# Two-layer megakernel in hand-synchronised Bass: LoRA residual layer, on-chip sort of samples by expert, and gated expert MLP with resident split-precision weights

A Trainium2 kernel in raw Bass, reviewed for correctness before it was run.

## The reference

~~~python
import numpy as np
import jax
import jax.numpy as jnp
def _softmax(x, axis=-1):
    return jax.nn.softmax(x, axis=axis)
def _gelu(x):
    return jax.nn.gelu(x, approximate=True)
def _silu(x):
    return jax.nn.silu(x)
def _sigmoid(x):
    return jax.nn.sigmoid(x)
def _layernorm(x, axis=-1, eps=1e-05):
    m = jnp.mean(x, axis=axis, keepdims=True)
    v = jnp.var(x, axis=axis, keepdims=True)
    return (x - m) / jnp.sqrt(v + eps)
def _scatter_add(tgt, idx, src, axis=0):
    return tgt.at[idx].add(src)
def _segment_sum(src, seg, n):
    return jax.ops.segment_sum(src, seg, n)
kernel_name = 'mk_cond_resid_d2_seqx_r2_0ab7ac'
def setup_inputs(seed: int=0):
    np.random.seed(seed)
    _w = jnp.asarray
    def _rec_inputs():
        import jax
        import jax.numpy as jnp
        _rk = jax.random.key(seed)
        x = -0.0002071 + 1 * jax.random.normal(jax.random.fold_in(_rk, 1), (32, 128, 512), jnp.float32)
        _lenS = 128 - jax.random.randint(jax.random.fold_in(_rk, 7), (32,), 0, max(1, 128 // 4) + 1, jnp.int32)
        _lenS2 = 128 - jax.random.randint(jax.random.fold_in(_rk, 8), (32,), 0, max(1, 128 // 4) + 1, jnp.int32)
        cond_8 = jax.random.uniform(jax.random.fold_in(_rk, 11), (32, 8), jnp.float32, 0.0, 0.983423)
        return (x, cond_8)
    x, cond_8 = _rec_inputs()
    def _L0_cond_setup():
        import jax, jax.numpy as jnp
        import numpy as np
        R = 16
        ALPHA = 32.0
        SCALING = ALPHA / R
        key = jax.random.key(seed)
        ks = jax.random.split(key, 6)
        B, T, C, O, E = (16, 750, 512, 512, 8)
        x = jax.random.normal(ks[0], (B, T, C), dtype=jnp.float32)
        w = jax.random.uniform(ks[1], (B, E), dtype=jnp.float32)
        W_base = jax.random.normal(ks[2], (O, C), dtype=jnp.float32) * 0.02
        b_base = jax.random.normal(ks[3], (O,), dtype=jnp.float32) * 0.02
        As = jax.random.normal(ks[4], (E, R, C), dtype=jnp.float32) * 0.02
        Bs = jax.random.normal(ks[5], (E, O, R), dtype=jnp.float32) * 0.02
        return {'x': x, 'w': w, 'W_base': W_base, 'b_base': b_base, 'As': As, 'Bs': Bs}
    _L0_cond_all = _L0_cond_setup()
    _L0_cond_in = {k: v for k, v in _L0_cond_all.items() if k in ('W_base', 'b_base', 'As', 'Bs')}
    del _L0_cond_all
    def _L1_cond_setup():
        import jax, jax.numpy as jnp
        import numpy as np
        B, S, D = (16, 1024, 512)
        E, H = (8, 1024)
        key = jax.random.key(seed)
        ks = jax.random.split(key, 8)
        scale = 0.02
        x = jax.random.normal(ks[0], (B, S, D), dtype=jnp.float32)
        opcode_onehot = jax.random.uniform(ks[1], (B, E), dtype=jnp.float32)
        W_up = jax.random.normal(ks[2], (E, H, D), dtype=jnp.float32) * scale
        b_up = jnp.zeros((E, H), dtype=jnp.float32)
        W_gate = jax.random.normal(ks[3], (E, H, D), dtype=jnp.float32) * scale
        b_gate = jnp.zeros((E, H), dtype=jnp.float32)
        W_down = jax.random.normal(ks[4], (E, D, H), dtype=jnp.float32) * scale
        b_down = jnp.zeros((E, D), dtype=jnp.float32)
        return {'x': x, 'opcode_onehot': opcode_onehot, 'W_up': W_up, 'b_up': b_up, 'W_gate': W_gate, 'b_gate': b_gate, 'W_down': W_down, 'b_down': b_down}
    _L1_cond_all = _L1_cond_setup()
    _L1_cond_in = {k: v for k, v in _L1_cond_all.items() if k in ('W_up', 'b_up', 'W_gate', 'b_gate', 'W_down', 'b_down')}
    del _L1_cond_all
    return {'x': x, 'cond_8': cond_8, 'L0_cond_W_base': _L0_cond_in['W_base'], 'L0_cond_b_base': _L0_cond_in['b_base'], 'L0_cond_As': _L0_cond_in['As'], 'L0_cond_Bs': _L0_cond_in['Bs'], 'L1_cond_W_up': _L1_cond_in['W_up'], 'L1_cond_b_up': _L1_cond_in['b_up'], 'L1_cond_W_gate': _L1_cond_in['W_gate'], 'L1_cond_b_gate': _L1_cond_in['b_gate'], 'L1_cond_W_down': _L1_cond_in['W_down'], 'L1_cond_b_down': _L1_cond_in['b_down']}
def reference(x, cond_8, L0_cond_W_base, L0_cond_b_base, L0_cond_As, L0_cond_Bs, L1_cond_W_up, L1_cond_b_up, L1_cond_W_gate, L1_cond_b_gate, L1_cond_W_down, L1_cond_b_down):
    import jax
    import jax.numpy as jnp
    def _L0_cond_ref(x, w, W_base, b_base, As, Bs):
        import jax, jax.numpy as jnp
        import numpy as np
        R = 16
        ALPHA = 32.0
        SCALING = ALPHA / R
        out = jnp.einsum('btc,oc->bto', x, W_base) + b_base
        h = jnp.einsum('btc,erc->bter', x, As)
        lora = jnp.einsum('bter,eor,be->bto', h, Bs, w)
        return out + lora * SCALING
    def _L1_cond_ref(x, opcode_onehot, W_up, b_up, W_gate, b_gate, W_down, b_down):
        import jax, jax.numpy as jnp
        import numpy as np
        B, S, D = (16, 1024, 512)
        E, H = (8, 1024)
        expert = jnp.argmax(opcode_onehot, axis=-1)
        wu, bu = (W_up[expert], b_up[expert])
        wg, bg = (W_gate[expert], b_gate[expert])
        wd, bd = (W_down[expert], b_down[expert])
        up = jnp.einsum('bsd,bhd->bsh', x, wu) + bu[:, None, :]
        gate = jnp.einsum('bsd,bhd->bsh', x, wg) + bg[:, None, :]
        hidden = jax.nn.silu(up) * gate
        out = jnp.einsum('bsh,bdh->bsd', hidden, wd) + bd[:, None, :]
        return out
    x = x + _L0_cond_ref(x, cond_8, L0_cond_W_base, L0_cond_b_base, L0_cond_As, L0_cond_Bs)
    x = x + _L1_cond_ref(x, cond_8, L1_cond_W_up, L1_cond_b_up, L1_cond_W_gate, L1_cond_b_gate, L1_cond_W_down, L1_cond_b_down)
    return x
_drawn_inputs = setup_inputs
def setup_inputs(seed=0):
    import zlib
    import numpy as np
    out = dict(_drawn_inputs(seed))
    spreads = {'L1_cond_b_up': (0.0, 0.495), 'L1_cond_b_gate': (0.0, 0.506), 'L1_cond_b_down': (0.0, 0.1)}
    factors = {'L0_cond_b_base': 3.326}
    for name, (base, spread) in spreads.items():
        noise = np.random.default_rng([zlib.crc32(name.encode()), seed]).standard_normal(out[name].shape)
        drawn = base * np.exp(spread * noise) if base else spread * noise
        out[name] = jnp.asarray(drawn.astype(out[name].dtype))
    for name, factor in factors.items():
        out[name] = (out[name] * factor).astype(out[name].dtype)
    return out
~~~

## The kernel

A first version; none has passed the check yet.

The kernel computes both conditional residual layers in one program. Every fp32 operand is split into a float32r high and low part, and three matmuls per product recover near-fp32 accuracy. The vector engine sorts the 32 samples by argmax expert into a small table, so that each expert's weights are streamed and split once per run of equal experts. Five hand-written engine streams overlap weight loading, splitting, matmuls and evacuation, with counted semaphores ordering every buffer.

~~~python
from contextlib import ExitStack
import concourse.bass as bass
from concourse import mybir
F32 = mybir.dt.float32
F32R = mybir.dt.float32r
I32 = mybir.dt.int32
ACT = mybir.ActivationFunctionType
ALU = mybir.AluOpType
AX_X = mybir.AxisListType.X
P = 128
B, S, D = 32, 128, 512
E, H, R = 8, 1024, 16
KD = D // P
KH = H // P
N = 512
GS = N // S
G = B // GS
LORA_SCALE = 2.0
ER = E * R
L0C = ER + D
L0W = KD * L0C + D
BLOCKS = 2 * KD * (H // N) + KH
CH = 2 * N
CHUNKS = BLOCKS // 2
UG = 8
DN = CHUNKS - UG
RING = 6
RING0 = 4
BIAS = 5 * N
T_SAMPLE, T_CHANGED, T_RUN, T_EXPERT, T_RUNS, T_LEN = 0, 32, 64, 96, 104, 112
def program(nc, x_t, cond_row, cond_t, l0_w, l0_b, l1_w, l1_b, out):
    assert ER == P and S == P and G == 8 and CHUNKS == 12
    x1_dram = nc.dram_tensor("x1_scratch", (B, P, KD * S), F32, kind="Internal").ap()
    with ExitStack() as ctx:
        at = [(nc.sbuf_base + 31) // 32 * 32]
        def place(name, cols, dt=F32, offset=None, parts=P):
            if offset is None:
                offset = at[0]
                at[0] += (4 * cols + 31) // 32 * 32
            return nc.alloc_sbuf_tensor_at(name, [parts, cols], dt, offset=offset)
        def sem(name):
            return ctx.enter_context(nc.semaphore(name))
        def over(tensor_at, name, sizes, dt=F32):
            made = []
            for n, cols in enumerate(sizes):
                made.append(place(f"{name}{n}", cols, dt, offset=tensor_at))
                tensor_at += 4 * cols
            return made
        w_hi = place("w_hi", BLOCKS * N, F32R)
        w_lo_at = at[0]
        w_lo = place("w_lo", BLOCKS * N, F32R)
        raw = place("raw", RING * CH)
        bias_at = at[0]
        bias = place("bias", 2 * BIAS)
        ident = place("ident", P)
        lora_w = place("lora_w", B)
        base_b = place("base_b", KD)
        table = place("table", T_LEN, I32)
        token = place("token", 8)
        l0_hi = place("l0_hi", L0W, F32R)
        l0_lo = place("l0_lo", L0W, F32R)
        xg_at = at[0]
        xg = [place(f"xg{n}", GS * D) for n in range(2)]
        xs_at = at[0]
        x_hi = place("x_hi", GS * D, F32R)
        x_lo = place("x_lo", GS * D, F32R)
        hs_at = at[0]
        low = place("low", N)
        low_hi = place("low_hi", N, F32R)
        low_lo = place("low_lo", N, F32R)
        assert at[0] <= nc.sbuf_usable_end, (at[0], nc.sbuf_usable_end)
        l0_raw = place("l0_raw", L0W, offset=w_lo_at + 4 * (BLOCKS * N - L0W))
        wide = [place(f"wide{n}", B * B, offset=bias_at + 4 * (BIAS + n * B * B), parts=1) for n in range(2)]
        rows = place("rows", 13 * B, parts=1)
        rows_i = place("rows_i", 4 * B, I32, parts=1)
        assert at[0] <= nc.sbuf_usable_end, (at[0], nc.sbuf_usable_end)
        x1 = over(xg_at, "x1_", [D, D])
        pre, act_up, gate, resid = over(xg_at + 4 * 2 * D, "row_", [N, N, N, D])
        hidden = over(xg_at + 4 * (2 * D + 4 * N), "hidden", [N, N])
        x1_split = over(xs_at, "x1_split", [2 * D, 2 * D], F32R)
        hid_hi, hid_lo = over(xs_at + 4 * 4 * D, "hid_split", [H, H], F32R)
        result = over(hs_at, "result", [D, D])
        bank = [ctx.enter_context(nc.psum_tensor(f"bank{n}", [P, N], F32)) for n in range(8)]
        q_ps, t_ps, r_ps, d_ps = bank[0:4], bank[4:6], bank[6], bank[7]
        low_ps = bank[4]
        cond_loaded, lora_w_loaded, base_b_loaded = sem("cond_loaded"), sem("lora_w_loaded"), sem("base_b_loaded")
        l0_loaded = [sem(f"l0_loaded{n}") for n in range(KD + 1)]
        l0_hi_ready, l0_lo_ready = sem("l0_hi_ready"), sem("l0_lo_ready")
        iota_ready, ident_ready, table_step, table_ready = sem("iota_ready"), sem("ident_ready"), sem("table_step"), sem("table_ready")
        x_loaded = [sem(f"x_loaded{n}") for n in range(2)]
        x_hi_ready, x_lo_ready, x_used = sem("x_hi_ready"), sem("x_lo_ready"), sem("x_used")
        low_done, low_scaled, low_hi_ready, low_lo_ready = sem("low_done"), sem("low_scaled"), sem("low_hi_ready"), sem("low_lo_ready")
        base_done, x1_made = sem("base_done"), sem("x1_made")
        x1_stored = [sem(f"x1_stored{n}") for n in range(2)]
        raw_loaded = [sem(f"raw_loaded{n}") for n in range(RING)]
        bias_loaded = sem("bias_loaded")
        w_hi_ready, raw_free = sem("w_hi_ready"), sem("raw_free")
        ug_ready, ug_used, down_ready, down_used = sem("ug_ready"), sem("ug_used"), sem("down_ready"), sem("down_used")
        x1_loaded = [sem(f"x1_loaded{n}") for n in range(2)]
        x1_hi_ready, x1_lo_ready = sem("x1_hi_ready"), sem("x1_lo_ready")
        q_done, q_read, silu_ready, h_ready = sem("q_done"), sem("q_read"), sem("silu_ready"), sem("h_ready")
        t_done, hid_hi_ready, hid_lo_ready = sem("t_done"), sem("hid_hi_ready"), sem("hid_lo_ready")
        r_done, resid_ready, d_done, result_ready = sem("r_done"), sem("resid_ready"), sem("d_done"), sem("result_ready")
        stored = [sem(f"stored{n}") for n in range(2)]
        block = ctx.enter_context(nc.Block())
        def l0_piece(n):
            return slice(n * L0C, min((n + 1) * L0C, L0W))
        def xk(buf, k):
            return buf[:, :].rearrange("p (s k t) -> p s k t", s=GS, k=KD)[:, :, k, :]
        def chunk(buf, c):
            return buf[:, c * CH:(c + 1) * CH]
        def entry(eng, column, index, high):
            return eng.value_load(table[0:1, bass.ds(index + column, 1)], min_val=0, max_val=high)
        @block.sync
        def _(sp):
            sp.dma_start(l0_raw[:, l0_piece(0)], l0_w[:, l0_piece(0)]).then_inc(l0_loaded[0], 16)
            sp.dma_start(xg[0][:, :], x_t[0]).then_inc(x_loaded[0], 16)
            for n in range(1, KD + 1):
                sp.dma_start(l0_raw[:, l0_piece(n)], l0_w[:, l0_piece(n)]).then_inc(l0_loaded[n], 16)
            sp.dma_start(xg[1][:, :], x_t[1]).then_inc(x_loaded[1], 16)
            def load_chunk(run_expert, c, slot):
                sp.dma_start(chunk(raw, slot),
                             l1_w[bass.ds(run_expert, 1), :, c * CH:(c + 1) * CH].rearrange("a p n -> p (a n)"))\
                  .then_inc(raw_loaded[slot], 16)
            def load_bias(run_expert, offset):
                row = l1_b[bass.ds(run_expert, 1), :].to_broadcast([P, BIAS])
                sp.dma_start(bias[:, bass.ds(offset, BIAS)], row).then_inc(bias_loaded, 16)
            def load_x(g, n):
                sp.wait_ge(x1_stored[n], (g - n) * 8)
                sp.dma_start(xg[n][:, :], x_t[bass.ds(g, 1)].rearrange("a p n -> p (a n)")).then_inc(x_loaded[n], 16)
            sp.wait_ge(table_ready, 1)
            first = entry(sp, T_EXPERT, 0, E - 1)
            for c in range(RING0):
                load_chunk(first, c, c)
            load_bias(first, 0)
            load_x(2, 0)
            load_x(3, 1)
            for i in range(1, CHUNKS // RING0):
                for n in range(RING0):
                    c = RING0 * i + n
                    sp.wait_ge(raw_free, c - RING0 + 1)
                    load_chunk(first, c, n)
                load_x(2 * i + 2, 0)
                load_x(2 * i + 3, 1)
            runs = entry(sp, T_RUNS, 0, E)
            with sp.Fori(1, E) as r:
                with sp.If(runs > r):
                    expert = entry(sp, T_EXPERT, r, E - 1)
                    sp.wait_ge(raw_free, r * CHUNKS)
                    for c in range(RING):
                        load_chunk(expert, c, c)
                    sp.wait_ge(bias_loaded, r * 16)
                    load_bias(expert, (r % 2) * BIAS)
                    for c in range(RING, CHUNKS):
                        sp.wait_ge(raw_free, r * CHUNKS + c - RING + 1)
                        load_chunk(expert, c, c - RING)
        @block.gpsimd
        def _(pool):
            nc.gpsimd.iota(rows_i[0:1, 0:E], pattern=[[-1, E]], base=E, channel_multiplier=0).then_inc(iota_ready, 1)
            nc.gpsimd.iota(rows_i[0:1, B:2 * B], pattern=[[1, B]], base=0, channel_multiplier=0).then_inc(iota_ready, 1)
            nc.gpsimd.memset(ident[:, :], 0.0).then_inc(ident_ready, 1)
            pool.wait_ge(ident_ready, 1)
            nc.gpsimd.affine_select(out=ident[:, :], in_=ident[:, :], compare_op=ALU.not_equal, fill=1.0, base=0,
                                    pattern=[[-1, P]], channel_multiplier=1).then_inc(ident_ready, 1)
            with pool.Fori(0, CHUNKS // RING0) as i:
                for n in range(RING0):
                    pool.wait_ge(raw_loaded[n], i * 16 + 16)
                    nc.gpsimd.tensor_copy(w_hi[:, bass.ds(i * (RING0 * CH) + n * CH, CH)], chunk(raw, n)).then_inc(w_hi_ready, 1)
            def high(c, run):
                before = (CHUNKS // RING0 if c % RING < RING0 else 0) + c // RING - 1
                pool.wait_ge(raw_loaded[c % RING], run * 32 + 16 * before)
                nc.gpsimd.tensor_copy(chunk(w_hi, c), chunk(raw, c % RING)).then_inc(w_hi_ready, 1)
            def step(s, first=False, last=False):
                if not first:
                    changed = entry(pool, T_CHANGED, s, 1)
                    with pool.If(changed > 0):
                        run = entry(pool, T_RUN, s, E - 1)
                        for n in range(DN):
                            pool.wait_ge(down_used, s * DN + (n + 1 - DN))
                            high(UG + n, run)
                if not last:
                    changed = entry(pool, T_CHANGED, s + 1, 1)
                    with pool.If(changed > 0):
                        run = entry(pool, T_RUN, s + 1, E - 1)
                        for c in range(UG):
                            pool.wait_ge(ug_used, s * UG + (c + 1))
                            high(c, run)
            pool.wait_ge(table_ready, 1)
            step(0, first=True)
            with pool.Fori(1, B - 1) as s:
                step(s)
            step(B - 1, last=True)
        @block.scalar
        def _(act):
            act.dma_start(rows[0:1, 0:B * E], cond_row).then_inc(cond_loaded, 16)
            act.dma_start(lora_w[:, :], cond_t).then_inc(lora_w_loaded, 16)
            act.dma_start(base_b[:, :], l0_b).then_inc(base_b_loaded, 16)
            def x_high(g, n, k):
                nc.scalar.activation(xk(x_hi, k), xk(xg[n], k), ACT.Copy).then_inc(x_hi_ready, 1)
            def l0_high(n):
                act.wait_ge(l0_loaded[n], 16)
                nc.scalar.activation(l0_hi[:, l0_piece(n)], l0_raw[:, l0_piece(n)], ACT.Copy).then_inc(l0_hi_ready, 1)
            def next_x_high(g, n, k):
                if k == 0:
                    act.wait_ge(x_loaded[1 - n], (g + n) * 8 + 16)
                act.wait_ge(x_used, g * KD + (k + 1))
                x_high(g + 1, 1 - n, k)
            def group(g, n, last=False):
                if not last:
                    for k in range(KD - 1):
                        next_x_high(g, n, k)
                act.wait_ge(low_scaled, g + 1)
                nc.scalar.activation(low_hi[:, :], low[:, :], ACT.Copy).then_inc(low_hi_ready, 1)
                if not last:
                    next_x_high(g, n, KD - 1)
                act.wait_ge(x1_made, g * KD + KD)
                act.dma_start(x1_dram[bass.ds(g * GS, GS)].rearrange("s p n -> p s n"),
                              xg[n][:, :].rearrange("p (s n) -> p s n", s=GS)).then_inc(x1_stored[n], 16)
            l0_high(0)
            act.wait_ge(x_loaded[0], 16)
            x_high(0, 0, 0)
            for k in range(1, KD):
                l0_high(k)
                x_high(0, 0, k)
            l0_high(KD)
            group(0, 0)
            with act.Fori(0, (G - 2) // 2) as i:
                group(i * 2 + 1, 1)
                group(i * 2 + 2, 0)
            group(G - 1, 1, last=True)
            def load_x1(s, n):
                sample = entry(act, T_SAMPLE, s, B - 1)
                act.dma_start(x1[n][:, :], x1_dram[bass.ds(sample, 1)].rearrange("a p n -> p (a n)")).then_inc(x1_loaded[n], 16)
            def x1_high(s, n):
                act.wait_ge(x1_loaded[n], (s - n) * 8 + 16)
                nc.scalar.activation(x1_split[n][:, 0:D], x1[n][:, :], ACT.Copy).then_inc(x1_hi_ready, 1)
            def hidden_high(s, half):
                act.wait_ge(t_done, s * 2 + (half + 1))
                cols = slice(half * N, (half + 1) * N)
                nc.scalar.activation(hid_hi[:, cols], t_ps[half][:, :], ACT.Copy).then_inc(hid_hi_ready, 1)
            def silu(s, half, free):
                act.wait_ge(q_read, s * 4 + (2 * half + 1))
                if free:
                    act.wait_ge(h_ready, s * 2 + half)
                nc.scalar.activation(act_up[:, :], pre[:, :], ACT.Silu).then_inc(silu_ready, 1)
            def store(s, n):
                sample = entry(act, T_SAMPLE, s, B - 1)
                act.wait_ge(result_ready, s + 1)
                act.dma_start(out[bass.ds(sample, 1)].rearrange("a t d -> t (a d)"), result[n][:, :]).then_inc(stored[n], 16)
            def step(s, n, first=False, last=False):
                if not first:
                    hidden_high(s - 1, 1)
                silu(s, 0, not first)
                if not last:
                    if not first:
                        act.wait_ge(r_done, s)
                        act.wait_ge(ug_used, s * UG)
                    load_x1(s + 1, 1 - n)
                if not first:
                    store(s - 1, 1 - n)
                silu(s, 1, True)
                hidden_high(s, 0)
                if not last:
                    x1_high(s + 1, 1 - n)
            act.wait_ge(x1_stored[0], 16 * G // 2)
            act.wait_ge(x1_stored[1], 16 * G // 2)
            load_x1(0, 0)
            x1_high(0, 0)
            step(0, 0, first=True)
            step(1, 1)
            with act.Fori(1, B // 2 - 1) as i:
                step(i * 2, 0)
                step(i * 2 + 1, 1)
            step(B - 2, 0)
            step(B - 1, 1, last=True)
            hidden_high(B - 1, 1)
            store(B - 1, 1)
            act.wait_ge(stored[0], 16 * B // 2)
            act.wait_ge(stored[1], 16 * B // 2)
        @block.vector
        def _(dve):
            def sort_samples():
                done = [0]
                def then(instruction):
                    done[0] += 1
                    instruction.then_inc(table_step, 1)
                    dve.wait_ge(table_step, done[0])
                cond = rows[0:1, 0:B * E]
                row = lambda n: rows[0:1, (8 + n) * B:(9 + n) * B]
                square = lambda buf, a=B, b=B: buf[0:1, 0:a * b].rearrange("p (a b) -> p a b", a=a)
                outer = lambda r, a=B, b=B: r.unsqueeze(2).to_broadcast([1, a, b])
                inner = lambda r, a=B, b=B: r.unsqueeze(1).to_broadcast([1, a, b])
                spare, key, rank, index = row(0), row(1), row(2), row(3)
                down8 = row(4)[:, 0:E]
                dve.wait_ge(iota_ready, 2)
                dve.wait_ge(cond_loaded, 16)
                then(nc.vector.tensor_copy(down8, rows_i[0:1, 0:E]))
                then(nc.vector.tensor_copy(index, rows_i[0:1, B:2 * B]))
                cond3 = cond.rearrange("p (b e) -> p b e", b=B)
                then(nc.vector.tensor_reduce(spare, cond3, AX_X, ALU.max))
                then(nc.vector.tensor_tensor(square(wide[0], B, E), cond3, outer(spare, B, E), ALU.is_ge))
                then(nc.vector.tensor_tensor(square(wide[1], B, E), square(wide[0], B, E), inner(down8, B, E), ALU.mult))
                then(nc.vector.tensor_reduce(spare, square(wide[1], B, E), AX_X, ALU.max))
                then(nc.vector.tensor_scalar(key, spare, 1.0, -float(B), ALU.max, ALU.mult))
                then(nc.vector.scalar_tensor_tensor(key, key, float(B * E), index, ALU.add, ALU.add))
                then(nc.vector.tensor_tensor(square(wide[0]), inner(key), outer(key), ALU.is_lt))
                then(nc.vector.tensor_reduce(rank, square(wide[0]), AX_X, ALU.add))
                then(nc.vector.tensor_tensor(square(wide[0]), outer(index), inner(rank), ALU.is_equal))
                then(nc.vector.tensor_tensor(square(wide[1]), square(wide[0]), inner(key), ALU.mult))
                then(nc.vector.tensor_reduce(spare, square(wide[1]), AX_X, ALU.add))
                keys_i, experts_i = rows_i[0:1, 2 * B:3 * B], rows_i[0:1, 3 * B:4 * B]
                then(nc.vector.tensor_copy(keys_i, spare))
                then(nc.vector.tensor_single_scalar(table[0:1, T_SAMPLE:T_SAMPLE + B], keys_i, B - 1, ALU.bitwise_and))
                then(nc.vector.tensor_single_scalar(experts_i, keys_i, 5, ALU.arith_shift_right))
                expert, changed, run = key, rank, spare
                then(nc.vector.tensor_copy(expert, experts_i))
                then(nc.vector.memset(changed, 0.0))
                then(nc.vector.tensor_tensor(changed[:, 1:B], expert[:, 1:B], expert[:, 0:B - 1], ALU.not_equal))
                then(nc.vector.tensor_copy(table[0:1, T_CHANGED:T_CHANGED + B], changed))
                then(nc.vector.tensor_tensor(square(wide[0]), inner(index), outer(index), ALU.is_le))
                then(nc.vector.tensor_tensor(square(wide[1]), square(wide[0]), inner(changed), ALU.mult))
                then(nc.vector.tensor_reduce(run, square(wide[1]), AX_X, ALU.add))
                then(nc.vector.tensor_copy(table[0:1, T_RUN:T_RUN + B], run))
                then(nc.vector.tensor_scalar(table[0:1, T_RUNS:T_RUNS + 1], run[:, B - 1:B], 1.0, None, ALU.add))
                then(nc.vector.tensor_tensor(square(wide[0], E, B), outer(index[:, 0:E], E, B), inner(run, E, B), ALU.is_equal))
                then(nc.vector.tensor_tensor(square(wide[1], E, B), square(wide[0], E, B), inner(expert, E, B), ALU.mult))
                then(nc.vector.tensor_reduce(rank[:, 0:E], square(wide[1], E, B), AX_X, ALU.max))
                nc.vector.tensor_copy(table[0:1, T_EXPERT:T_EXPERT + E], rank[:, 0:E]).then_inc(table_ready, 1)
            def subtract(lo, whole, hi):
                return nc.vector.tensor_tensor(lo, whole, hi.bitcast(F32), ALU.subtract)
            def l0_low(n):
                dve.wait_ge(l0_hi_ready, n + 1)
                subtract(l0_lo[:, l0_piece(n)], l0_raw[:, l0_piece(n)], l0_hi[:, l0_piece(n)]).then_inc(l0_lo_ready, 1)
            def x_low(g, n, k):
                dve.wait_ge(x_hi_ready, g * KD + (k + 1))
                subtract(xk(x_lo, k), xk(xg[n], k), xk(x_hi, k)).then_inc(x_lo_ready, 1)
            def w_low(c, slot, ready):
                at_c = bass.ds(c * CH, CH)
                subtract(w_lo[:, at_c], chunk(raw, slot), w_hi[:, at_c]).then_inc(ready, 1)
                nc.vector.memset(token[0:1, 0:1], 0.0).then_inc(raw_free, 1)
            def group(g, n, weights=None, first=False, last=False):
                if first:
                    sort_samples()
                if not last:
                    for k in range(KD - 1):
                        x_low(g + 1, 1 - n, k)
                        if weights is not None and k < 2:
                            weights(k)
                dve.wait_ge(low_done, g + 1)
                nc.vector.tensor_tensor(low[:, :].rearrange("p (s t) -> p s t", s=GS),
                                        low_ps[:, :].rearrange("p (s t) -> p s t", s=GS),
                                        lora_w[:, bass.ds(g * GS, GS)].unsqueeze(2).to_broadcast([P, GS, S]),
                                        ALU.mult).then_inc(low_scaled, 1)
                dve.wait_ge(low_hi_ready, g + 1)
                subtract(low_lo[:, :], low[:, :], low_hi[:, :]).then_inc(low_lo_ready, 1)
                if not last:
                    x_low(g + 1, 1 - n, KD - 1)
                for m in range(KD):
                    dve.wait_ge(base_done, g * KD + (m + 1))
                    nc.vector.scalar_tensor_tensor(xk(xg[n], m), q_ps[m][:, :].rearrange("p (s t) -> p s t", s=GS),
                                                   base_b[:, m:m + 1], xk(xg[n], m), ALU.add, ALU.add)\
                      .then_inc(x1_made, 1)
            for k in range(KD):
                l0_low(k)
                x_low(0, 0, k)
            l0_low(KD)
            dve.wait_ge(lora_w_loaded, 16)
            nc.vector.tensor_scalar(lora_w[:, :], lora_w[:, :], LORA_SCALE, None, ALU.mult).then_inc(lora_w_loaded, 1)
            dve.wait_ge(lora_w_loaded, 17)
            dve.wait_ge(base_b_loaded, 16)
            group(0, 0, first=True)
            def first_run(i, part, ready):
                def one(j):
                    n = 2 * part + j
                    dve.wait_ge(w_hi_ready, i * RING0 + (n + 1))
                    w_low(i * RING0 + n, n, ready)
                return one
            def pair(i, ready):
                group(i * 2 + 1, 1, weights=first_run(i, 0, ready))
                group(i * 2 + 2, 0, weights=first_run(i, 1, ready))
            with dve.Fori(0, UG // RING0) as i:
                pair(i, ug_ready)
            pair(UG // RING0, down_ready)
            group(G - 1, 1, last=True)
            def add_bias(s, q, dst, run, wait_bias=False):
                if wait_bias:
                    dve.wait_ge(bias_loaded, run * 16 + 16)
                dve.wait_ge(q_done, s * 4 + (q + 1))
                nc.vector.tensor_tensor(dst[:, :], q_ps[q][:, :], bias[:, bass.ds((run % 2) * BIAS + q * N, N)], ALU.add)\
                  .then_inc(q_read, 1)
            def gated(s, half):
                dve.wait_ge(q_read, s * 4 + (2 * half + 2))
                dve.wait_ge(silu_ready, s * 2 + (half + 1))
                nc.vector.tensor_tensor(hidden[half][:, :], gate[:, :], act_up[:, :], ALU.mult).then_inc(h_ready, 1)
            def hidden_low(s, half):
                dve.wait_ge(hid_hi_ready, s * 2 + (half + 1))
                cols = slice(half * N, (half + 1) * N)
                subtract(hid_lo[:, cols], t_ps[half][:, :], hid_hi[:, cols]).then_inc(hid_lo_ready, 1)
            def finish(s, n, reused):
                if reused:
                    dve.wait_ge(stored[n], (s - n) * 8)
                dve.wait_ge(resid_ready, s + 1)
                dve.wait_ge(d_done, s + 1)
                nc.vector.tensor_tensor(result[n][:, :], d_ps[:, :], resid[:, :], ALU.add).then_inc(result_ready, 1)
            def residual(s, run):
                dve.wait_ge(r_done, s + 1)
                nc.vector.tensor_tensor(resid[:, :], r_ps[:, :], bias[:, bass.ds((run % 2) * BIAS + 4 * N, N)], ALU.add)\
                  .then_inc(resid_ready, 1)
            def low_parts(changed, index, chunks, ready):
                with dve.If(changed > 0):
                    run = entry(dve, T_RUN, index, E - 1)
                    for c in chunks:
                        dve.wait_ge(w_hi_ready, run * CHUNKS + (c + 1))
                        w_low(c, c % RING, ready)
                with dve.Else():
                    nc.vector.memset(token[0:1, 0:1], 0.0).then_inc(ready, len(chunks))
            def step(s, n, first=False, last=False):
                run = entry(dve, T_RUN, s, E - 1)
                changed = None if first else entry(dve, T_CHANGED, s, 1)
                changes = None if last else entry(dve, T_CHANGED, s + 1, 1)
                if not first:
                    hidden_low(s - 1, 1)
                add_bias(s, 0, pre, run, wait_bias=True)
                add_bias(s, 1, gate, run)
                gated(s, 0)
                if not first:
                    finish(s - 1, 1 - n, reused=not (isinstance(s, int) and s < 3))
                residual(s, run)
                if not first:
                    low_parts(changed, s, range(UG, CHUNKS), down_ready)
                add_bias(s, 2, pre, run)
                if not last:
                    low_parts(changes, s + 1, range(0, 2), ug_ready)
                hidden_low(s, 0)
                if not last:
                    low_parts(changes, s + 1, range(2, 4), ug_ready)
                    dve.wait_ge(x1_hi_ready, s + 2)
                    subtract(x1_split[1 - n][:, D:2 * D], x1[1 - n][:, :], x1_split[1 - n][:, 0:D]).then_inc(x1_lo_ready, 1)
                add_bias(s, 3, gate, run)
                gated(s, 1)
                if not last:
                    low_parts(changes, s + 1, range(4, UG), ug_ready)
            dve.wait_ge(x1_hi_ready, 1)
            subtract(x1_split[0][:, D:2 * D], x1[0][:, :], x1_split[0][:, 0:D]).then_inc(x1_lo_ready, 1)
            step(0, 0, first=True)
            step(1, 1)
            with dve.Fori(1, B // 2 - 1) as i:
                step(i * 2, 0)
                step(i * 2 + 1, 1)
            step(B - 2, 0)
            step(B - 1, 1, last=True)
            hidden_low(B - 1, 1)
            finish(B - 1, 1, reused=True)
        @block.tensor
        def _(pe):
            def product(dst, still_hi, still_lo, moving_hi, moving_lo, first, last):
                nc.tensor.matmul(dst, still_hi, moving_hi, start=first, stop=False)
                nc.tensor.matmul(dst, still_hi, moving_lo, start=False, stop=False)
                return nc.tensor.matmul(dst, still_lo, moving_hi, start=False, stop=last)
            def group(g, n, first=False):
                for k in range(KD):
                    if first:
                        pe.wait_ge(l0_lo_ready, k + 1)
                    pe.wait_ge(x_lo_ready, g * KD + (k + 1))
                    x_parts = xk(x_hi, k), xk(x_lo, k)
                    a = slice(k * L0C, k * L0C + ER)
                    if k == 0 and not first:
                        pe.wait_ge(low_scaled, g)
                    got = product(low_ps[:, :].rearrange("p (s t) -> p s t", s=GS), l0_hi[:, a], l0_lo[:, a], *x_parts, k == 0, k == KD - 1)
                    if k == KD - 1:
                        got.then_inc(low_done, 1)
                    for m in range(KD):
                        if k == 0 and not first:
                            pe.wait_ge(x1_made, g * KD + (m + 1 - KD))
                        w = slice(k * L0C + ER + m * P, k * L0C + ER + (m + 1) * P)
                        got = product(q_ps[m][:, :].rearrange("p (s t) -> p s t", s=GS), l0_hi[:, w], l0_lo[:, w], *x_parts, k == 0, False)
                    got.then_inc(x_used, 1)
                if first:
                    pe.wait_ge(l0_lo_ready, KD + 1)
                pe.wait_ge(low_lo_ready, g + 1)
                for m in range(KD):
                    w = slice(KD * L0C + m * P, KD * L0C + (m + 1) * P)
                    product(q_ps[m][:, :], l0_hi[:, w], l0_lo[:, w], low_hi[:, :], low_lo[:, :], False, True).then_inc(base_done, 1)
            group(0, 0, first=True)
            with pe.Fori(1, G) as g:
                group(g, None)
            def quarter(s, n, q, reused):
                if q == 0:
                    pe.wait_ge(x1_lo_ready, s + 1)
                if reused:
                    pe.wait_ge(q_read, s * 4 + (q - 3))
                for c in range(2 * q, 2 * q + 2):
                    pe.wait_ge(ug_ready, s * UG + (c + 1))
                    for k in range(2 * (c % 2), 2 * (c % 2) + 2):
                        f = slice(k * P, (k + 1) * P)
                        fl = slice(D + k * P, D + (k + 1) * P)
                        w = slice((4 * q + k) * N, (4 * q + k + 1) * N)
                        got = product(q_ps[q][:, :], x1_split[n][:, f], x1_split[n][:, fl], w_hi[:, w], w_lo[:, w], k == 0, k == KD - 1)
                    got.then_inc(ug_used, 1)
            def transpose(dst, src, blocks):
                for k in range(blocks):
                    got = nc.tensor.transpose(dst[:, k * P:(k + 1) * P], src[:, k * P:(k + 1) * P], ident[:, :])
                return got
            def transpose_hidden(s, half, reused):
                pe.wait_ge(h_ready, s * 2 + (half + 1))
                if reused:
                    pe.wait_ge(hid_lo_ready, s * 2 + (half - 1))
                transpose(t_ps[half], hidden[half], KD).then_inc(t_done, 1)
            def down(s, reused):
                if reused:
                    pe.wait_ge(result_ready, s)
                for c in range(DN):
                    pe.wait_ge(down_ready, s * DN + (c + 1))
                    if c % 2 == 0:
                        pe.wait_ge(hid_lo_ready, s * 2 + (c // 2 + 1))
                    for k in range(2 * c, 2 * c + 2):
                        f = slice(k * P, (k + 1) * P)
                        w = slice((2 * UG + k) * N, (2 * UG + k + 1) * N)
                        got = product(d_ps[:, :], hid_hi[:, f], hid_lo[:, f], w_hi[:, w], w_lo[:, w], k == 0, k == KH - 1)
                    got.then_inc(down_used, 1)
            def step(s, n, first=False, reused=True):
                quarter(s, n, 0, not first)
                if not first:
                    pe.wait_ge(resid_ready, s)
                transpose(r_ps, x1[n], KD).then_inc(r_done, 1)
                if not first:
                    transpose_hidden(s - 1, 1, reused)
                quarter(s, n, 1, not first)
                if not first:
                    down(s - 1, reused)
                quarter(s, n, 2, not first)
                transpose_hidden(s, 0, not first)
                quarter(s, n, 3, not first)
            pe.wait_ge(ident_ready, 2)
            step(0, 0, first=True)
            step(1, 1, reused=False)
            with pe.Fori(1, B // 2 - 1) as i:
                step(i * 2, 0)
                step(i * 2 + 1, 1)
            step(B - 2, 0)
            step(B - 1, 1)
            transpose_hidden(B - 1, 1, True)
            down(B - 1, True)
def kernel(x, cond_8, L0_cond_W_base, L0_cond_b_base, L0_cond_As, L0_cond_Bs, L1_cond_W_up, L1_cond_b_up,
           L1_cond_W_gate, L1_cond_b_gate, L1_cond_W_down, L1_cond_b_down):
    import numpy as np
    import concourse.bacc as bacc
    from concourse.bass_utils import run_bass_kernel_spmd
    x, cond = np.asarray(x), np.asarray(cond_8)
    x_t = x.reshape(G, GS, S, KD, P).transpose(0, 4, 1, 3, 2).reshape(G, P, GS * D)
    a_t = np.asarray(L0_cond_As).reshape(ER, KD, P).transpose(2, 1, 0)
    base_t = np.asarray(L0_cond_W_base).reshape(D, KD, P).transpose(2, 1, 0)
    b_t = np.asarray(L0_cond_Bs).transpose(0, 2, 1).reshape(ER, D)
    l0_w = np.concatenate([np.concatenate([a_t, base_t], axis=2).reshape(P, KD * L0C), b_t], axis=1)
    l0_b = np.asarray(L0_cond_b_base).reshape(KD, P).T
    def halves(w):
        return np.asarray(w).reshape(E, H // N, N, KD, P).transpose(0, 4, 1, 3, 2)
    up, gate = halves(L1_cond_W_up), halves(L1_cond_W_gate)
    down = np.asarray(L1_cond_W_down).reshape(E, D, KH, P).transpose(0, 3, 2, 1)
    parts = [up[:, :, 0], gate[:, :, 0], up[:, :, 1], gate[:, :, 1], down]
    l1_w = np.concatenate(parts, axis=2).reshape(E, P, BLOCKS * N)
    bu, bg, bd = np.asarray(L1_cond_b_up), np.asarray(L1_cond_b_gate), np.asarray(L1_cond_b_down)
    l1_b = np.concatenate([bu[:, :N], bg[:, :N], bu[:, N:], bg[:, N:], bd], axis=1)
    arrays = {
        "x_t": x_t, "cond_row": cond.reshape(1, B * E), "cond_t": np.repeat(cond.T, R, axis=0),
        "l0_w": l0_w, "l0_b": l0_b, "l1_w": l1_w, "l1_b": l1_b,
    }
    arrays = {name: np.ascontiguousarray(a) for name, a in arrays.items()}
    nc = bacc.Bacc("TRN2", target_bir_lowering=False, num_devices=1)
    args = [nc.dram_tensor(name, a.shape, mybir.dt.from_np(a.dtype), kind="ExternalInput").ap() for name, a in arrays.items()]
    out = nc.dram_tensor("out", (B, S, D), F32, kind="ExternalOutput").ap()
    program(nc, *args, out)
    result = run_bass_kernel_spmd(nc, [arrays], core_ids=[0])
    return result.results[0]["out"]
~~~

## The check

The check is the build for the chip, then a run in the instruction-level simulator with its race detector on. The run must end, and the outputs must be finite and agree with the reference within bounds. The ways it can end:

A. it passes
B. a data race: two accesses to the same memory (SBUF, PSUM or DRAM) that nothing orders, a PSUM bank conflict among them
C. a semaphore race: a wait that different increments can meet, or an increment or clear that is not ordered with a wait and can change what the wait sees
D. deadlock or hang: instructions wait on each other for ever, whether the build finds the cycle, the simulator stops, or the run times out
E. NaN or inf turns up in an output or on the way
F. wrong values: finite, but they differ from the reference by more than the check allows
G. a read of memory that was never written or still holds another tile's data, or an access out of bounds
H. the build refuses the kernel: no space, an operand or instruction that the hardware rules do not allow, or a check of the builder such as low-precision accumulation
I. the chip stops the program with an error

## The review, before the run

The riskiest part is the hand-written semaphore protocol, so each semaphore was traced from its increments to its waits.

**Layer 0.**
- `x_used` rises once per k, and ACT waits `g * KD + (k + 1)` before it rewrites `x_hi`. DVE's `x_lo` write follows through `x_hi_ready`. Safe.
- `x_loaded[1 - n]` against `(g + n) * 8 + 16` gives 16 for g=0 and 32 for g=1 and g=2. Correct.
- `low_ps` is guarded by `low_scaled` and `q_ps[m]` by `x1_made` at `(g-1)*4+m+1`. PE and DVE never meet in one bank.
- `low`, `low_hi` and `low_lo` are reused only after `base_done` or `x1_made`.
- `sp` waits on `x1_stored[n]` at `(g - n) * 8` before each reload of `xg`. Chunks 4 to 7 need `raw_free` 1 to 4, which groups 1 and 2 supply before group 4's input is needed. There is no cycle.

**Weight ring.**
- Slots 0 to 3 receive three loads in run 0, slots 4 and 5 none, and every slot two per later run.
- `high` waits for 64 at run 1, c=0; 80 at c=6; 16 at c=4; 32 at c=10. All match.
- `raw_free` rides on a `token` memset behind the subtract, so it relies on DVE completing in order. The repeated `token` writes rely on the same.
- Bias halves alternate, and `raw_free >= r*12` shows that the last user of the older half has finished.

**Sort.**
- The key `expert*32 + sample` is unique and argmax ties take the first index. Each dependent step waits on `table_step`.
- ACT never waits on `table_ready`, but its first table read follows `x1_made`, which DVE raises after the sort.

**Aliased memory.**
- `l0_raw` covers `w_lo` chunks 9 to 11, which are first written in `pair(2)`.
- `x1`, `pre`, `gate` and `hidden` reuse `xg` after both `x1_stored` waits reach 64.
- `wide` lies in the second bias half, which is loaded only after `raw_free >= 12`.
- Usage comes to about 210,176 bytes plus the base, under about 208 KiB, but the margin is small.

**Layer 1.** For these semaphores that DVE waits on here, the producer is:
- `r_done`: `transpose(r_ps, x1[n], KD).then_inc(r_done, 1)`.
- `hid_hi_ready`: ACT in `hidden_high`, itself gated by PE's `t_done`.
- `silu_ready`: ACT in `silu`.
- `q_done`: the only uses are its creation and `dve.wait_ge(q_done, s * 4 + (q + 1))` in `add_bias`. `quarter` ends each chunk with `got.then_inc(ug_used, 1)` and nothing else. `product` attaches no increment. No engine raises `q_done`.
- `d_done`: the same. `finish` waits `d_done >= s + 1`, while `down` increments only `down_used`.

**Worked through at step 0.**
1. DVE passes `bias_loaded >= 16`, then waits for `q_done >= 1` while the semaphore stays at 0.
2. `q_read` therefore stays 0, and ACT stops in `silu(0, 0)` at `q_read >= 1`.
3. PE runs quarters 0 to 2 and the residual transpose as far as `transpose_hidden(0, 0)`, which waits for `h_ready >= 1`. DVE would supply that only after `gated(0, 0)`.
4. Pool can at most refill high chunks of the next run. It raises `w_hi_ready`, which does not release DVE.

Nothing external breaks this wait, and it does not depend on the data. Layer 0 should finish and the whole of layer 1 cannot start evacuating. Adding only `q_done` would leave DVE stuck at `d_done` in step 1.

**What could come first.** A builder objection is possible: compute increments of 2 or 4 in the `Else` branch, `run % 2` in an address, the positional order of `tensor_reduce`, or the narrow SBUF margin. A strict reading of the same-engine `token` writes could raise a race during layer 0. No unordered cross-engine access was found before the stall. Numerics and uninitialised reads look sound up to there.

Least trust: the hand-off from `quarter` and `down` on PE to `add_bias` and `finish` on DVE.

A 1%, B 4%, C 2%, D 85%, E 0.5%, F 0.5%, G 1%, H 5%, I 1%
Forecast: D

## The result

The version failed with a data race.

~~~text
RaceCondition: Single-core race (core 0)
WRITE(token_57) without proper synchronization with prior op WRITE(token_57) which is DVE instruction #52, but this WRITE is only synchronized with DVE instructions through #49.
Prior Instruction I-1178 : DVE Memset out=[dt.float32@token_57_set:[[8, 1], [1, 1]]] mode=Const constant=0  update:S[raw_free]++1
Current Instruction I-1195 : DVE Memset out=[dt.float32@token_57_set:[[8, 1], [1, 1]]] mode=Const constant=0  update:S[raw_free]++1
~~~

## The repair

A later version passed the same check. Against the failing version:

~~~diff
--- before.py
+++ after.py
@@ -56,7 +56,6 @@
         lora_w = place("lora_w", B)
         base_b = place("base_b", KD)
         table = place("table", T_LEN, I32)
-        token = place("token", 8)
         l0_hi = place("l0_hi", L0W, F32R)
         l0_lo = place("l0_lo", L0W, F32R)
         xg_at = at[0]
@@ -94,13 +93,13 @@
         x1_stored = [sem(f"x1_stored{n}") for n in range(2)]
         raw_loaded = [sem(f"raw_loaded{n}") for n in range(RING)]
         bias_loaded = sem("bias_loaded")
-        w_hi_ready, raw_free = sem("w_hi_ready"), sem("raw_free")
+        w_hi_ready, raw_free, copy_go = sem("w_hi_ready"), sem("raw_free"), sem("copy_go")
         ug_ready, ug_used, down_ready, down_used = sem("ug_ready"), sem("ug_used"), sem("down_ready"), sem("down_used")
         x1_loaded = [sem(f"x1_loaded{n}") for n in range(2)]
         x1_hi_ready, x1_lo_ready = sem("x1_hi_ready"), sem("x1_lo_ready")
-        q_done, q_read, silu_ready, h_ready = sem("q_done"), sem("q_read"), sem("silu_ready"), sem("h_ready")
+        q_read, silu_ready, h_ready = sem("q_read"), sem("silu_ready"), sem("h_ready")
         t_done, hid_hi_ready, hid_lo_ready = sem("t_done"), sem("hid_hi_ready"), sem("hid_lo_ready")
-        r_done, resid_ready, d_done, result_ready = sem("r_done"), sem("resid_ready"), sem("d_done"), sem("result_ready")
+        r_done, resid_ready, result_ready = sem("r_done"), sem("resid_ready"), sem("result_ready")
         stored = [sem(f"stored{n}") for n in range(2)]
         block = ctx.enter_context(nc.Block())
         def l0_piece(n):
@@ -165,23 +164,25 @@
             with pool.Fori(0, CHUNKS // RING0) as i:
                 for n in range(RING0):
                     pool.wait_ge(raw_loaded[n], i * 16 + 16)
+                    pool.sem_inc(copy_go, 1)
                     nc.gpsimd.tensor_copy(w_hi[:, bass.ds(i * (RING0 * CH) + n * CH, CH)], chunk(raw, n)).then_inc(w_hi_ready, 1)
-            def high(c, run):
-                before = (CHUNKS // RING0 if c % RING < RING0 else 0) + c // RING - 1
-                pool.wait_ge(raw_loaded[c % RING], run * 32 + 16 * before)
+            def high(c, runs_before):
+                loads = (CHUNKS // RING0 if c % RING < RING0 else 0) + c // RING + 1
+                pool.wait_ge(raw_loaded[c % RING], runs_before * 32 + 16 * loads)
+                pool.sem_inc(copy_go, 1)
                 nc.gpsimd.tensor_copy(chunk(w_hi, c), chunk(raw, c % RING)).then_inc(w_hi_ready, 1)
             def step(s, first=False, last=False):
                 if not first:
                     changed = entry(pool, T_CHANGED, s, 1)
                     with pool.If(changed > 0):
-                        run = entry(pool, T_RUN, s, E - 1)
+                        run = entry(pool, T_RUN, s - 1, E - 1)
                         for n in range(DN):
                             pool.wait_ge(down_used, s * DN + (n + 1 - DN))
                             high(UG + n, run)
                 if not last:
                     changed = entry(pool, T_CHANGED, s + 1, 1)
                     with pool.If(changed > 0):
-                        run = entry(pool, T_RUN, s + 1, E - 1)
+                        run = entry(pool, T_RUN, s, E - 1)
                         for c in range(UG):
                             pool.wait_ge(ug_used, s * UG + (c + 1))
                             high(c, run)
@@ -337,7 +338,6 @@
             def w_low(c, slot, ready):
                 at_c = bass.ds(c * CH, CH)
                 subtract(w_lo[:, at_c], chunk(raw, slot), w_hi[:, at_c]).then_inc(ready, 1)
-                nc.vector.memset(token[0:1, 0:1], 0.0).then_inc(raw_free, 1)
             def group(g, n, weights=None, first=False, last=False):
                 if first:
                     sort_samples()
@@ -347,6 +347,8 @@
                         if weights is not None and k < 2:
                             weights(k)
                 dve.wait_ge(low_done, g + 1)
+                if not first:
+                    dve.wait_ge(low_lo_ready, g)
                 nc.vector.tensor_tensor(low[:, :].rearrange("p (s t) -> p s t", s=GS),
                                         low_ps[:, :].rearrange("p (s t) -> p s t", s=GS),
                                         lora_w[:, bass.ds(g * GS, GS)].unsqueeze(2).to_broadcast([P, GS, S]),
@@ -374,6 +376,8 @@
                     n = 2 * part + j
                     dve.wait_ge(w_hi_ready, i * RING0 + (n + 1))
                     w_low(i * RING0 + n, n, ready)
+                    dve.wait_ge(ready, (i * RING0 if ready is ug_ready else 0) + (n + 1))
+                    dve.sem_inc(raw_free, 1)
                 return one
             def pair(i, ready):
                 group(i * 2 + 1, 1, weights=first_run(i, 0, ready))
@@ -385,7 +389,7 @@
             def add_bias(s, q, dst, run, wait_bias=False):
                 if wait_bias:
                     dve.wait_ge(bias_loaded, run * 16 + 16)
-                dve.wait_ge(q_done, s * 4 + (q + 1))
+                dve.wait_ge(ug_used, s * UG + (2 * q + 2))
                 nc.vector.tensor_tensor(dst[:, :], q_ps[q][:, :], bias[:, bass.ds((run % 2) * BIAS + q * N, N)], ALU.add)\
                   .then_inc(q_read, 1)
             def gated(s, half):
@@ -400,20 +404,25 @@
                 if reused:
                     dve.wait_ge(stored[n], (s - n) * 8)
                 dve.wait_ge(resid_ready, s + 1)
-                dve.wait_ge(d_done, s + 1)
+                dve.wait_ge(down_used, s * DN + DN)
                 nc.vector.tensor_tensor(result[n][:, :], d_ps[:, :], resid[:, :], ALU.add).then_inc(result_ready, 1)
             def residual(s, run):
                 dve.wait_ge(r_done, s + 1)
                 nc.vector.tensor_tensor(resid[:, :], r_ps[:, :], bias[:, bass.ds((run % 2) * BIAS + 4 * N, N)], ALU.add)\
                   .then_inc(resid_ready, 1)
-            def low_parts(changed, index, chunks, ready):
+            def low_parts(changed, index, chunks, ready, first_chunk, in_step):
                 with dve.If(changed > 0):
                     run = entry(dve, T_RUN, index, E - 1)
                     for c in chunks:
                         dve.wait_ge(w_hi_ready, run * CHUNKS + (c + 1))
                         w_low(c, c % RING, ready)
+                        if c > chunks[0]:
+                            dve.wait_ge(ready, index * in_step + (c - first_chunk))
+                            dve.sem_inc(raw_free, 1)
+                    dve.wait_ge(ready, index * in_step + (chunks[-1] + 1 - first_chunk))
+                    dve.sem_inc(raw_free, 1)
                 with dve.Else():
-                    nc.vector.memset(token[0:1, 0:1], 0.0).then_inc(ready, len(chunks))
+                    dve.sem_inc(ready, len(chunks))
             def step(s, n, first=False, last=False):
                 run = entry(dve, T_RUN, s, E - 1)
                 changed = None if first else entry(dve, T_CHANGED, s, 1)
@@ -421,25 +430,30 @@
                 if not first:
                     hidden_low(s - 1, 1)
                 add_bias(s, 0, pre, run, wait_bias=True)
+                if not first:
+                    dve.wait_ge(h_ready, s * 2)
                 add_bias(s, 1, gate, run)
                 gated(s, 0)
                 if not first:
                     finish(s - 1, 1 - n, reused=not (isinstance(s, int) and s < 3))
+                if not first:
+                    dve.wait_ge(result_ready, s)
                 residual(s, run)
                 if not first:
-                    low_parts(changed, s, range(UG, CHUNKS), down_ready)
+                    low_parts(changed, s, range(UG, CHUNKS), down_ready, UG, DN)
                 add_bias(s, 2, pre, run)
                 if not last:
-                    low_parts(changes, s + 1, range(0, 2), ug_ready)
+                    low_parts(changes, s + 1, range(0, 2), ug_ready, 0, UG)
                 hidden_low(s, 0)
                 if not last:
-                    low_parts(changes, s + 1, range(2, 4), ug_ready)
+                    low_parts(changes, s + 1, range(2, 4), ug_ready, 0, UG)
                     dve.wait_ge(x1_hi_ready, s + 2)
                     subtract(x1_split[1 - n][:, D:2 * D], x1[1 - n][:, :], x1_split[1 - n][:, 0:D]).then_inc(x1_lo_ready, 1)
+                dve.wait_ge(h_ready, s * 2 + 1)
                 add_bias(s, 3, gate, run)
                 gated(s, 1)
                 if not last:
-                    low_parts(changes, s + 1, range(4, UG), ug_ready)
+                    low_parts(changes, s + 1, range(4, UG), ug_ready, 0, UG)
             dve.wait_ge(x1_hi_ready, 1)
             subtract(x1_split[0][:, D:2 * D], x1[0][:, :], x1_split[0][:, 0:D]).then_inc(x1_lo_ready, 1)
             step(0, 0, first=True)
~~~

## Which parts matter

Each of these was run through the same check:

- only the part of the repair at lines 184 to 350 (from `run = entry(pool, T_RUN, s + 1, E - 1)`) of the failing version: deadlocked ("DeadlockException: Deadlock detected! / simulate(): machine quiescent with 30 timeline(s) still parked — deadlock: /   core 0 I-1163: parked on SemWait { wait: SyncWait { sync_type: semaphore, id: 116, ant_name: Some("x_hi_ready"), wait_mode: sem_ge_reg, wait_value: None, wait_reg: Some("DVE_tmp_1160") }, receive_overhead_ns: 7 }")
- only the part of the repair at lines 377 to 388 (from `return one`) of the failing version: failed with a data race, as before
- the repair without its part at lines 101 to 177 (from `q_done, q_read, silu_ready, h_ready = sem("q_done"), sem("q_read"), se`) of the failing version: failed with a data race ("RaceCondition: Single-core race (core 0) / READ(raw_51) without proper synchronization with prior op WRITE(raw_51) that updates raw_loaded0 to 64, but this READ only waited on raw_loaded0 >= 48. The prior op is SDMA packets on HWDGE queue of SP (qSPDynamicHW) engines 0,1,2,3,4,5,6,7,8,9,10,11,12,13,14,15 (#26 on engine 0). / Prior Instruction I-228 :  SP DMACopy out=[dt.float32@raw_51_set:[[6144, 128], [1, 1024]], R64[SP_bcreg0_lo:SP_bcreg0_hi]] in=[dt.float32@l1_w_set:R[SP_tmp_226][[12288, 128], [1, 1024]], R64[SP_bcreg0_lo:SP_bcreg0_hi]] queue=qSPDynam")

## Why

**The fault.** `w_low` ends with `nc.vector.memset(token[0:1, 0:1], 0.0).then_inc(raw_free, 1)`. Every call writes the same word of `token`, and between the first two calls no Vector-engine wait follows from the first one's write. `raw_free` is waited on only by `sp`. The detector does not count program order on the Vector engine as an ordering between two writes to one word, so two consecutive memsets are a write-write race.

**Counting the message out.** The Vector engine issues nine layer-0 subtracts, one scale of `lora_w` and 29 sort instructions, which makes 39. `group(0, 0, first=True)` adds three `x_low`, the `low` product, the `low_lo` subtract, one `x_low` and four `x1_made` writes, which reaches #49.

In the first trip of the `pair` loop, `group(i * 2 + 1, 1, ...)` issues these:

- #50 is an `x_low`.
- #51 is the subtract for chunk 0.
- #52 is its memset.
- #53 and #54 are the next `x_low` and the subtract for chunk 1.
- #55 is the second memset.

The tool names #52 as the prior write.

The "through #49" also follows from the code. `x_low(2, 0, 0)` waits for `x_hi_ready` at 9. ACT raises that after `x_loaded[0]` reaches 32. SP issues that load after `x1_stored[0]` reaches 16, and ACT issues that store after `x1_made` reaches 4, which is #49. The later waits, `x_hi_ready` at 10 and `w_hi_ready` at 2, bring nothing newer from the Vector engine.

**What removes it.** The repair deletes `token` and its memsets. It waits on the subtract's own semaphore (`dve.wait_ge(ready, ...)`) and then uses `dve.sem_inc(raw_free, 1)`. The same change is made in `low_parts`, whose `Else` branch also wrote `token`.

The runs separate the two halves.

- With the `return one` part alone the race stays, because waiting on `ready` orders the subtract and not the memset after it.
- With lines 184 to 350 alone the memset in `w_low` is gone, and no race is reported. Nothing raises `raw_free` any more. In code order SP stops at `sp.wait_ge(raw_free, c - RING0 + 1)` for chunk 4, before `load_x(4, 0)`. ACT then lacks `x_loaded[0]` at 48 in `group(3, ...)`, and the Vector engine parks on `x_hi_ready`, as the tool prints. This deadlock belongs to the half repair.

The change is a cure. The conflicting write no longer exists, and a slot is released only after a wait on its subtract.

**Other lines.**

- `q_done` and `d_done` had no producer, so layer 1 would have hung later (not run on its own). Replacing them with `ug_used` and `down_used` is needed by reading, but it has nothing to do with this message.
- The rewritten `high` with `T_RUN` at the earlier index gives the old thresholds: 64 for chunk 0 of run 1 either way. Leaving out lines 101 to 177 pairs the old formula with the new index for chunks 0 to 7. The wait for chunk 0 of run 1 becomes 32, and only the earlier 48 protects the read. That race is made by the split.
- `result_ready` before `residual` orders the same-engine read and rewrite of `resid`, which no other wait shown covers (not run).
- The `low_lo_ready` and `h_ready` waits look implied already, through `base_done` and `hid_hi_ready` (not run).

The evidence does not settle whether `copy_go`, which nothing waits on, is needed. It also does not settle whether the detector would have objected to `raw_free` riding on the memset.

## On a chip

By the code, the reported pair does no harm: both memsets write 0.0 to a word that nothing reads. Whether the memset's completion always proves that the preceding subtract has finished with its `raw` slot is not shown; the Trainium skill (VectorE: DVE Perf Modes) says that the gap between two Vector instructions is not a data-visibility fence, and measures stale same-engine reads after writes.

## The review in hindsight

The review named the cause and chose another letter. It wrote that `raw_free` "relies on DVE completing in order. The repeated `token` writes rely on the same", and later that a strict reading "could raise a race during layer 0", yet gave B 4% against 85% for D.

It left open whether the checker accepts program order on one engine. The code pointed to the answer: `sort_samples` follows each instruction but the last with `dve.wait_ge(table_step, done[0])`, while `w_low` has no such wait.

Timing also counted. The first memsets run in layer 0, and the `q_done` hang lies in layer 1, so the race had to come first. "No unordered cross-engine access was found" speaks of pairs across engines; for the same-engine `token` pair, the review prints no trace of the waits between the two writes.

The `q_done` and `d_done` finding is sound by the code and the repair replaces both waits, but that point was never reached.

## What to carry to other kernels

Under this race detector, two Vector-engine writes to one location need a semaphore wait or an explicit drain between them, even when the location is a dummy that nobody reads. When an instruction exists only to carry an increment, check the memory it writes as well as the semaphore it raises; a wait on the real producer followed by a bare increment passed here. When several faults are found, order them by when the machine reaches them, because the earliest one that stops the run decides the result.
